# A change to a kernel

A Trainium2 kernel in Tile. Each change is traced through the code before it is run; then its result is given, and at the end why.

## The inputs

From the reference program:

~~~python
kernel_name = 'mk_prb_d2_jaxref_r4_18b752'
~~~

The reference program's inputs, by name, type and shape:

~~~text
L0_attn_x: float32 [8, 512, 256]
L0_attn_W_DKV: float32 [256, 64]
L0_attn_W_UK: float32 [64, 256]
L0_attn_W_UV: float32 [64, 256]
L0_attn_W_UQ: float32 [256, 256]
L0_attn_W_O: float32 [256, 256]
L0_ffn_w1_w: float32 [1024, 256]
L0_ffn_w1_s: float32 [1024]
L0_ffn_w2_w: float32 [1024, 256]
L0_ffn_w2_s: float32 [1024]
L0_ffn_h1_w: float32 [1024, 1024]
L0_ffn_h1_s: float32 [1024]
L0_ffn_h2_w: float32 [1024, 1024]
L0_ffn_h2_s: float32 [1024]
L0_ffn_w3_w: float32 [256, 1024]
L0_ffn_w3_s: float32 [256]
L1_attn_Wqkv: float32 [768, 256]
L1_attn_Wout: float32 [256, 256]
L1_attn_Wpos: float32 [16, 4]
L1_attn_coeffs: float32 [4, 101]
L1_ffn_controller: float32 [256, 16, 4]
L1_ffn_f1: float32 [256, 16, 4, 64]
L1_ffn_f2: float32 [16, 4, 64, 256]
L1_ffn_bias: float32 [16, 4, 64]
~~~

## The kernel

This version passes the check below. Parts that the changes do not touch are left out, as marked.

~~~python
from collections import deque
from contextlib import ExitStack
import numpy as np
import concourse.bass as bass
import concourse.tile as tile
from concourse import mybir
from concourse._compat import with_exitstack
from concourse.masks import make_identity
F32 = mybir.dt.float32
F32R = mybir.dt.float32r
I32 = mybir.dt.int32
BF16 = mybir.dt.bfloat16
AF = mybir.ActivationFunctionType
ALU = mybir.AluOpType
AX = mybir.AxisListType
PSUM = bass.MemoryType.PSUM
DRAM = bass.MemoryType.DRAM
P = 128
B, S, D = 8, 512, 256
NT = B * S // P
TPB = S // P
H, HD = 16, 16
LAT = 64
HID = 1024
NO = HID // P
NTAP, NFILT, RES = 101, 4, 128
ES, ESZ, NE = 64, 64, 16
SKEW = 896
BIG = 1e30
EPS = 1e-5
C_GM = 0
C_TIE = 8
C_REV = 24
C_CAUSAL = 152
C_AFTER = 664
C_ALL = 792
# ... lines 37 to 47 left out
    at = idx[None, :] - np.arange(NTAP)[:, None]
# ... lines 49 to 52 left out
def block_kernel(ctx: ExitStack, tc: tile.TileContext, a: dict, out: bass.AP):
    nc = tc.nc
    cpool = ctx.enter_context(tc.tile_pool(name="const", bufs=1))
    dram = ctx.enter_context(tc.tile_pool(name="dram", bufs=1, space=DRAM))
    turn = [0]
    def evacuate(dst, src):
        turn[0] ^= 1
        if turn[0]:
            nc.vector.tensor_copy(dst, src)
        else:
            nc.scalar.copy(dst, src)
    x = {}
    def fetch_x(pool, b, src):
        x[b] = pool.tile([P, TPB, D], F32, tag="x", name="x")
        nc.sync.dma_start(x[b], src[b * S : (b + 1) * S, :].rearrange("(t p) d -> p t d", p=P))
    def leave_x(b, dst):
        nc.sync.dma_start(dst[b * S : (b + 1) * S, :].rearrange("(t p) d -> p t d", p=P), x[b])
    x1d = dram.tile([B * S, D], F32, name="x1d")
    x2d = dram.tile([B * S, D], F32, name="x2d")
    xnd = dram.tile([B * P, 2 * S], F32, name="xnd")
    cst = cpool.tile([P, C_ALL], F32, name="cst")
    nc.scalar.dma_start(cst, a["cst"])
    ident = cpool.tile([P, P], F32, name="ident")
    make_identity(nc, ident)
    def load_k(pool, name, width, eng, k=D):
        t = pool.tile([P, k // P, width], F32, name=name)
        eng.dma_start(t, a[name].rearrange("(k p) n -> p k n", p=P))
        return t
    mv = cpool.tile([P, 2, NT, 2], F32, name="mv")
    rstd = cpool.tile([P, 2, NT], F32, name="rstd")
    def norm_stats(layer, b, pool):
        for t in range(TPB):
            st = pool.tile([P, 6], F32, tag="bn", name="bn")
            nc.vector.bn_stats(st, x[b][:, t, :])
            nc.vector.bn_aggr(mv[:, layer, b * TPB + t, :], st)
        ve = pool.tile([P, TPB], F32, tag="ve", name="ve")
        nc.vector.tensor_scalar_add(ve, mv[:, layer, b * TPB : (b + 1) * TPB, 1], EPS)
        sd = pool.tile([P, TPB], F32, tag="sd", name="sd")
        nc.scalar.activation(sd, ve, AF.Sqrt)
        r0 = pool.tile([P, TPB], F32, tag="r0", name="r0")
        nc.vector.reciprocal(r0, sd)
        r2 = pool.tile([P, TPB], F32, tag="r2", name="r2")
        nc.vector.tensor_mul(r2, r0, r0)
        nc.vector.tensor_mul(r2, r2, ve)
        nc.vector.tensor_scalar(r2, r2, -0.5, 1.5, ALU.mult, ALU.add)
        nc.vector.tensor_mul(rstd[:, layer, b * TPB : (b + 1) * TPB], r0, r2)
    def normalise(layer, b, t, dst):
        i = b * TPB + t
        nc.vector.tensor_scalar(
            dst, x[b][:, t, :], mv[:, layer, i, 0:1], rstd[:, layer, i : i + 1], ALU.subtract, ALU.mult
        )
    def transpose_tiles(srcs, dst, psum, tag):
        for i in range(0, len(srcs), 2):
            ps = psum.tile([P, 2, 2, P], F32, tag=tag, name="xT_ps")
            for j in range(2):
                for d in range(2):
                    nc.tensor.transpose(ps[:, d, j, :], srcs[i + j][:, d * P : (d + 1) * P], ident)
            evacuate(
                dst[:, :, i * P : (i + 2) * P],
                ps.rearrange("p d j q -> p d (j q)"),
            )
    ROW_M = 96
    identb = cpool.tile([P, P], BF16, name="identb")
    nc.vector.tensor_copy(identb, ident)
    after = cpool.tile([P, P], BF16, name="after")
    nc.vector.tensor_copy(after, cst[:, C_AFTER : C_AFTER + P])
    def split(pool, ps, scale, dst):
        hi = pool.tile([P, S], F32R, tag="hi", name="hi")
        nc.scalar.activation(hi, ps, AF.Copy, scale=scale)
        lo = pool.tile([P, S], F32R, tag="lo", name="lo")
        nc.vector.scalar_tensor_tensor(lo, ps, scale, hi.bitcast(F32), ALU.mult, ALU.subtract)
        rows = dst.rearrange("(h l i) t -> l h i t", l=2, i=HD)
        for part, t in enumerate((hi, lo)):
            nc.sync.dma_start(rows[part], t.bitcast(F32))
    class Attention:
        def __init__(self, st, causal, order, lag, stacks, bias_of, w_out, prep, done, cn_bufs):
            self.causal, self.order, self.lag, self.bias_of = causal, order, lag, bias_of
            self.w_out, self.prep, self.done = w_out, prep, done
            pool = lambda name, bufs, **k: st.enter_context(tc.tile_pool(name=name, bufs=bufs, **k))
            self.ps_s = pool("ps_s", 2, space=PSUM)
            self.ps_t = pool("ps_t", 3, space=PSUM)
            self.ps_c = pool("ps_c", 1, space=PSUM)
            self.ps_m = pool("ps_m", 2, space=PSUM)
            self.fixed = pool("stacks", 1)
            self.work = pool("aw", 2)
            self.pts = pool("pts", 10)
            self.prp = pool("prep", 2)
            self.cnp = pool("cn", cn_bufs)
            self.stacks = []
            for i in range(stacks):
                qs = self.fixed.tile([P, 4, S], F32R, name=f"qs{i}")
                ks = self.fixed.tile([P, 4, S], F32R, name=f"ks{i}")
                for t, v in ((qs, 0.0), (ks, -1.0)):
                    nc.gpsimd.memset(t[64:, :, :].bitcast(F32), 0.0)
                nc.gpsimd.memset(ks[ROW_M : ROW_M + 2, :, :].bitcast(F32), -1.0)
                self.stacks.append((qs, ks))
            self.vst = []
            for i in range(2 if causal else 1):
                v = self.fixed.tile([P, 4, TPB, 4, 2 * HD], F32, name=f"vst{i}")
                nc.gpsimd.memset(v, 1.0)
                self.vst.append(v)
            self.qd = {b: dram.tile([2 * D, S], F32, name=f"qd{int(causal)}{b}") for b in range(B)}
            self.kd = {b: dram.tile([2 * D, S], F32, name=f"kd{int(causal)}{b}") for b in range(B)}
            self.vd = {b: dram.tile([P, 4 * S], F32, name=f"vd{int(causal)}{b}") for b in range(B)}
            self.jobs = {}
            self.cn = {}
            self.tasks = deque()
        def keep_v(self, b, t, v_ps):
            nc.vector.tensor_copy(
                self.vst[b % len(self.vst)][:, :, t : t + 2, :, :HD].rearrange("p g j r e -> p j g r e"),
                v_ps.rearrange("p j (g r e) -> p j g r e", g=4, e=HD),
            )
        def leave_v(self, b):
            nc.sync.dma_start(self.vd[b], self.vst[b % len(self.vst)].rearrange("p g j r e -> p (g j r e)"))
        def load(self, t):
            if t >= len(self.order):
                return
            b, g = self.order[t]
            qs, ks = self.stacks[t % len(self.stacks)]
            rows = slice(g * 8 * HD, (g + 1) * 8 * HD)
            q = self.qd[b][rows, :].rearrange("(r p) t -> p r t", p=2 * HD)
            k = self.kd[b][rows, :].rearrange("(r p) t -> p r t", p=2 * HD)
            for i in range(2):
                nc.sync.dma_start(qs[32 * i : 32 * i + 32].bitcast(F32), q)
            nc.sync.dma_start(ks[0:32].bitcast(F32), k)
            nc.sync.dma_start(ks[32:48].bitcast(F32), k[16:32])
            nc.sync.dma_start(ks[48:64].bitcast(F32), k[0:16])
            v = self.work.tile([P, TPB, 4, 2 * HD], F32, tag="v", name="v", bufs=len(self.stacks))
            nc.sync.dma_start(v.rearrange("p j r e -> p (j r e)"), self.vd[b][:, g * S : (g + 1) * S])
            least = self.work.tile([P, TPB, 4], F32, tag="least", name="least", bufs=3)
            self.jobs[t] = {"qs": qs, "ks": ks, "v": v, "least": least, "p": {}}
        def first(self, s, r):
            t, c = divmod(s, 4)
            job = self.jobs[t]
            width = (c + 1) * P if self.causal else S
            n = max(width, 256)
            ps = self.ps_s.tile([P, S], F32, tag="s", name="s_ps")
            nc.tensor.matmul(
                ps[:, :n],
                lhsT=job["qs"][:ROW_M, r, c * P : (c + 1) * P],
                rhs=job["ks"][:ROW_M, r, :n],
                start=True,
                stop=True,
            )
            if self.causal:
                add = cst[:, C_CAUSAL + 384 - c * P : C_CAUSAL + S]
            else:
                add = self.bias_of(self.order[t][1], r, c)
            junk = self.work.tile([P, S], F32, tag="junk", name="junk")
            nc.vector.tensor_tensor_reduce(
                junk[:, :width], ps[:, :width], add, 1.0, 3e38, ALU.add, ALU.min, job["least"][:, c, r : r + 1]
            )
        def maxima(self, t):
            job = self.jobs[t]
            parts = self.work.tile([P, TPB, 2, 4], F32R, tag="parts", name="parts")
            nc.vector.tensor_copy(parts[:, :, 0, :], job["least"])
            nc.vector.tensor_tensor(parts[:, :, 1, :], job["least"], parts[:, :, 0, :].bitcast(F32), ALU.subtract)
            yield
            ps = self.ps_m.tile([8, S], F32, tag="m", name="m_ps")
            for c in range(TPB):
                nc.tensor.transpose(
                    ps[:, c * P : (c + 1) * P], parts[:, c].rearrange("p l r -> p (l r)").bitcast(F32), ident
                )
            rows = self.work.tile([8, S], F32R, tag="rows", name="rows")
            nc.scalar.copy(rows, ps)
            for part in range(2):
                nc.sync.dma_start(
                    job["qs"][ROW_M + part : ROW_M + part + 1].bitcast(F32), rows[4 * part : 4 * part + 4, :].bitcast(F32)
                )
            yield
        def second(self, n, r):
            t, j = divmod(n, 4)
            job = self.jobs[t]
            lo = j * P if self.causal else 0
            base = min(lo, 256)
            ps = self.ps_t.tile([P, S], F32, tag="t", name="t_ps")
            nc.tensor.matmul(
                ps[:, base:],
                lhsT=job["ks"][:, r, j * P : (j + 1) * P],
                rhs=job["qs"][:, r, base:],
                start=True,
                stop=not self.causal,
            )
            pt = self.pts.tile([P, S], F32, tag="pt", name="pt")
            src = ps
            if self.causal:
                nc.tensor.matmul(ps[:, lo : lo + P], lhsT=identb, rhs=after, start=False, stop=True)
            else:
                nc.vector.tensor_tensor(pt, ps, self.bias_of(self.order[t][1], r, j), ALU.add)
                src = pt
            nc.scalar.activation(pt[:, lo:], src[:, lo:], AF.Exp, scale=-1.0)
            job["p"][j, r] = pt
        def weigh(self, n):
            t, j = divmod(n, 4)
            job = self.jobs[t]
            lo = j * P if self.causal else 0
            if j == 0:
                job["ctx"] = self.ps_c.tile([P, S], F32, tag="c", name="ctx_ps")
            for r in range(4):
                nc.tensor.matmul(
                    job["ctx"][32 * r : 32 * r + 32, lo:],
                    lhsT=job["v"][:, j, r, :],
                    rhs=job["p"].pop((j, r))[:, lo:],
                    start=(j == 0),
                    stop=(j == 3),
                )
        def finish(self, t):
            b, g = self.order[t]
            cx = self.work.tile([P, S], F32, tag="cx", name="cx")
            nc.scalar.copy(cx, self.jobs[t]["ctx"])
            del self.jobs[t]
            yield
            tp = self.ps_m.tile([P, TPB, P], F32, tag="m", name="tp_ps")
            for c in range(TPB):
                nc.tensor.transpose(tp[:, c, :], cx[:, c * P : (c + 1) * P], ident)
            by_head = tp.rearrange("p c (r e) -> p c r e", e=2 * HD)
            inv = self.work.tile([P, TPB, 4], F32, tag="inv", name="inv")
            nc.vector.reciprocal(inv, by_head[:, :, :, HD])
            if b not in self.cn:
                self.cn[b] = self.cnp.tile([P, TPB, D], F32, tag="cn", name="cn")
            nc.vector.tensor_tensor(
                self.cn[b][:, :, g * 4 * HD : (g + 1) * 4 * HD].rearrange("p c (r e) -> p c r e", e=HD),
                by_head[:, :, :, :HD],
                inv.unsqueeze(3).to_broadcast([P, TPB, 4, HD]),
                ALU.mult,
            )
            yield
            if g < 3:
                return
            cn = self.cn.pop(b)
            cnT = self.work.tile([P, 2, S], F32, tag="cnT", name="cnT")
            for d in range(2):
                ps = self.ps_m.tile([P, S], F32, tag="m", name="ct_ps")
                for c in range(TPB):
                    nc.tensor.transpose(ps[:, c * P : (c + 1) * P], cn[:, c, d * P : (d + 1) * P], ident)
                nc.scalar.copy(cnT[:, d, :], ps)
                yield
            for c in range(0, TPB, 2):
                ps = self.ps_m.tile([P, 2, D], F32, tag="m", name="o_ps")
                for i in range(2):
                    for d in range(2):
                        nc.tensor.matmul(
                            ps[:, i, :],
                            lhsT=cnT[:, d, (c + i) * P : (c + i + 1) * P],
                            rhs=self.w_out[:, d, :],
                            start=(d == 0),
                            stop=(d == 1),
                        )
                nc.vector.tensor_add(x[b][:, c : c + 2, :], x[b][:, c : c + 2, :], ps)
                yield
            self.done(b)
        def run(self, extra):
            jobs = len(self.order)
            behind = deque()
            def advance(queue, n=1):
                for _ in range(n):
                    while queue:
                        try:
                            next(queue[0])
                            break
                        except StopIteration:
                            queue.popleft()
            for task in extra(-1):
                for _ in task:
                    pass
            self.load(0)
            for n in range(-self.lag, 4 * jobs + 3):
                s = n + self.lag
                if s < 4 * jobs and s % 4 == 0:
                    while self.tasks:
                        advance(self.tasks)
                    self.tasks.extend(extra(s // 4))
                if s < 4 * jobs and s % 4 == 1:
                    self.load(s // 4 + 1)
                for r in range(4):
                    if s < 4 * jobs:
                        self.first(s, r)
                    if 0 <= n < 4 * jobs:
                        self.second(n, r)
                    if r % 2:
                        advance(behind)
                    advance(self.tasks)
                if 0 <= n - 1 < 4 * jobs:
                    self.weigh(n - 1)
                    if n % 4 == 0:
                        behind.append(self.finish((n - 1) // 4))
                        advance(behind) if len(behind) == 1 else None
                if s < 4 * jobs and s % 4 == 3:
                    behind.appendleft(self.maxima(s // 4))
            while behind:
                advance(behind)
    def project(pool, psum, tag, lhs_of, rhs_of, nk, n_chunks):
        for m in range(n_chunks):
            ps = psum.tile([P, S], F32, tag=tag, name="proj_ps")
            for k in range(nk):
                nc.tensor.matmul(ps, lhsT=lhs_of(k, m), rhs=rhs_of(k), start=(k == 0), stop=(k == nk - 1))
            yield m, ps
    vbias = dram.tile([H, 2 * S], F32, name="vbias")
    with ExitStack() as layer0:
        wpool = layer0.enter_context(tc.tile_pool(name="ffw", bufs=1))
        scales = {}
        for name in ("s1", "s2", "sh1", "sh2"):
            scales[name] = wpool.tile([P, NO], F32, name=name)
            nc.gpsimd.dma_start(scales[name], a[name])
        s3 = wpool.tile([P, D], F32, name="s3")
        nc.gpsimd.dma_start(s3, a["s3"].partition_broadcast(P))
        ffw = (("w1T", D, HID), ("w2T", D, HID), ("h1T", HID, HID), ("h2T", HID, HID), ("w3T", HID, D))
        copied = {n: dram.tile([k, w], F32, name=f"{n}_c") for n, k, w in ffw}
        somed = dram.tile([P, 1], I32, name="somed")
        flag = wpool.tile([1, 1], I32, name="flag")
        def look_at_weights(pool):
            bits = pool.tile([P, HID], I32, name="bits")
            nc.vector.memset(bits, 0)
            for n, k, w in ffw:
                nc.scalar.dma_start(copied[n], a[n])
                rows = HID // w
                for r in range(0, k // P, rows):
                    st = pool.tile([P, rows, w], F32, tag="st", name="st", bufs=2)
                    nc.scalar.dma_start(st, a[n][r * P : (r + rows) * P, :].rearrange("(k p) n -> p k n", p=P))
                    nc.vector.tensor_tensor(
                        bits, bits, st.rearrange("p k n -> p (k n)").bitcast(I32), ALU.bitwise_or
                    )
                    yield
            some = pool.tile([P, 1], I32, name="some")
            nc.vector.tensor_single_scalar(bits, bits, 4095, ALU.bitwise_and)
            nc.vector.tensor_reduce(some, bits, AX.X, ALU.max)
            nc.sync.dma_start(somed, some)
            row = pool.tile([1, P], I32, name="row")
            nc.sync.dma_start(row, somed.rearrange("p o -> o p"))
            nc.vector.tensor_reduce(flag, row, AX.X, ALU.max)
            yield
        with ExitStack() as st:
            qkvw = st.enter_context(tc.tile_pool(name="qkvw", bufs=1))
            wdkv = load_k(qkvw, "wdkv", LAT, nc.scalar)
            wuq = load_k(qkvw, "wuq", D, nc.scalar)
            wuk = qkvw.tile([LAT, D], F32, name="wuk")
            nc.scalar.dma_start(wuk, a["wuk"])
            wuv = qkvw.tile([LAT, D], F32, name="wuv")
            nc.scalar.dma_start(wuv, a["wuv"])
            wo = load_k(qkvw, "wo", D, nc.scalar)
            xpool = st.enter_context(tc.tile_pool(name="x0", bufs=4))
            sp = st.enter_context(tc.tile_pool(name="setup", bufs=1))
            looks = look_at_weights(sp)
            coef = sp.tile([NFILT, NTAP], F32, name="coef")
            nc.gpsimd.dma_start(coef, a["coeffs"])
            wpos = sp.tile([NFILT, H], F32, name="wpos")
            nc.gpsimd.dma_start(wpos, a["wposT"])
            def bias_by_distance():
                t_ps = att.ps_m.tile([NTAP, H], F32, tag="m", name="t_ps")
                nc.tensor.matmul(t_ps, lhsT=coef, rhs=wpos, start=True, stop=True)
                taps = sp.tile([NTAP, H], F32, name="taps")
                nc.vector.tensor_scalar_mul(taps, t_ps, -1.0)
                yield
                for i in range(2):
                    half = slice(i * S, (i + 1) * S)
                    ramp = sp.tile([NTAP, S], F32, tag="ramp", name="ramp")
                    nc.gpsimd.dma_start(ramp, a["ramp"][:, half])
                    vb_ps = att.ps_m.tile([H, S], F32, tag="m", name="vb_ps")
                    nc.tensor.matmul(vb_ps, lhsT=taps, rhs=ramp, start=True, stop=True)
                    vb = sp.tile([H, S], F32, tag="vb", name="vb")
                    evacuate(vb, vb_ps)
                    nc.gpsimd.dma_start(vbias[:, half], vb)
                    yield
            def prep0(b):
                pool, psum = att.prp, att.ps_m
                fetch_x(xpool, b, a["x"])
                norm_stats(0, b, pool)
                xn = [pool.tile([P, D], F32, tag="xn", name="xn", bufs=4) for _ in range(TPB)]
                for t in range(TPB):
                    normalise(0, b, t, xn[t])
                yield
                xnT = pool.tile([P, 2, S], F32, tag="xnT", name="xnT")
                for i in range(0, TPB, 2):
                    transpose_tiles(xn[i : i + 2], xnT[:, :, i * P : (i + 2) * P], psum, "m")
                    yield
                nc.sync.dma_start(xnd[b * P : (b + 1) * P, :], xnT.rearrange("p k n -> p (k n)"))
                c_ps = psum.tile([LAT, S], F32, tag="m", name="c_ps")
                for k in range(2):
                    nc.tensor.matmul(c_ps, lhsT=wdkv[:, k, :], rhs=xnT[:, k, :], start=(k == 0), stop=(k == 1))
                ckv = pool.tile([LAT, S], F32, tag="ckv", name="ckv")
                evacuate(ckv, c_ps)
                yield
                for m, ps in project(
                    pool, psum, "m", lambda k, m: wuq[:, k, m * P : (m + 1) * P], lambda k: xnT[:, k, :], 2, 2
                ):
                    split(pool, ps, -(HD**-0.5), att.qd[b][2 * m * P : 2 * (m + 1) * P, :])
                    yield
                for m, ps in project(pool, psum, "m", lambda k, m: wuk[:, m * P : (m + 1) * P], lambda k: ckv, 1, 2):
                    split(pool, ps, 1.0, att.kd[b][2 * m * P : 2 * (m + 1) * P, :])
                    yield
                for t in range(0, TPB, 2):
                    v_ps = psum.tile([P, 2, D], F32, tag="m", name="v_ps")
                    for j in range(2):
                        nc.tensor.matmul(
                            v_ps[:, j, :], lhsT=ckv[:, (t + j) * P : (t + j + 1) * P], rhs=wuv, start=True, stop=True
                        )
                    att.keep_v(b, t, v_ps)
                    yield
                att.leave_v(b)
            def extra0(t):
                if t < 0:
                    return [prep0(0)]
                more = []
                if t % 4 == 0 and t // 4 + 1 < B:
                    more.append(prep0(t // 4 + 1))
                if t == 2:
                    more.append(bias_by_distance())
                if t % 4 in (2, 3):
                    more.append(iter([next(looks, None) for _ in range(2)]))
                return more
            att = Attention(
                st, True, [(b, g) for b in range(B) for g in range(4)], 7, 4, None, wo, None, lambda b: leave_x(b, x1d), 2
            )
            att.run(extra0)
            for _ in looks:
                pass
        def feed_forward(fast):
            WT = F32R if fast else F32
            with ExitStack() as st:
                wp = st.enter_context(tc.tile_pool(name="ffm", bufs=1))
                xin = st.enter_context(tc.tile_pool(name="ffx", bufs=2))
                hid = st.enter_context(tc.tile_pool(name="hid", bufs=2))
                tmp = st.enter_context(tc.tile_pool(name="fft", bufs=2))
                ps_f = st.enter_context(tc.tile_pool(name="ps_f", bufs=6, space=PSUM))
                ps_o = st.enter_context(tc.tile_pool(name="ps_o", bufs=2, space=PSUM))
                xT = {}
                def fetch(b):
                    xT[b] = xin.tile([P, 2, S], F32, tag="xT", name="xT")
                    nc.sync.dma_start(xT[b].rearrange("p k n -> p (k n)"), xnd[b * P : (b + 1) * P, :])
                    fetch_x(xin, b, x1d)
                fetch(0)
                ws = {}
                for n, k, w in ffw:
                    ws[n] = wp.tile([P, k // P, w], WT, name=f"{n}_m")
                    src = (copied[n] if fast else a[n]).rearrange("(k p) n -> p k n", p=P)
                    dst = ws[n].bitcast(F32) if fast else ws[n]
                    for q in range(0, k // P, 2):
                        nc.sync.dma_start(dst[:, q : q + 2, :], src[:, q : q + 2, :])
                def parts(t, k, value):
                    if not fast:
                        return
                    nc.vector.tensor_copy(t[0][:, k, :], value)
                    nc.vector.tensor_tensor(t[1][:, k, :], value, t[0][:, k, :].bitcast(F32), ALU.subtract)
                def hidden(n):
                    if fast:
                        return [hid.tile([P, n, S], F32R, tag=f"h{n}{i}", name=f"h{n}{i}") for i in range(2)]
                    return [hid.tile([P, n, S], F32, tag=f"h{n}", name=f"h{n}")]
                def product(ps, pairs):
                    for i, (l, r) in enumerate(pairs):
                        nc.tensor.matmul(ps, lhsT=l, rhs=r, start=(i == 0), stop=(i == len(pairs) - 1))
                for b in range(B):
# ... lines 504 to 512 left out
                    def place(t, o):
                        return tmp.tile([P, S], F32, tag="hf", name="hf") if fast else t[0][:, o, :]
                    for o in range(NO):
                        cols = slice(o * P, (o + 1) * P)
                        gate = ps_f.tile([P, S], F32, tag="f", name="gate")
                        product(gate, [(ws["w1T"][:, k, cols], p[:, k, :]) for k in range(2) for p in xs])
                        val = ps_f.tile([P, S], F32, tag="f", name="val")
                        product(val, [(ws["w2T"][:, k, cols], p[:, k, :]) for k in range(2) for p in xs])
                        sg = tmp.tile([P, S], F32, tag="sg", name="sg")
# ... lines 522 to 525 left out
                    for w, sc in (("h1T", "sh1"), ("h2T", "sh2")):
                        hb = hidden(NO)
                        for o in range(NO):
                            cols = slice(o * P, (o + 1) * P)
                            ps = ps_f.tile([P, S], F32, tag="f", name="hid_ps")
# ... lines 531 to 535 left out
                    for t in range(TPB):
                        rows = slice(t * P, (t + 1) * P)
                        ps = ps_o.tile([P, D], F32, tag="o", name="ffo")
                        product(ps, [(p[:, k, rows], ws["w3T"][:, k, :]) for k in range(NO) for p in ha])
                        y = tmp.tile([P, D], F32, tag="y", name="y")
# ... lines 541 to 549 left out
    x3d = dram.tile([B * S, D], F32, name="x3d")
    xn1d = dram.tile([B * S, D], F32, name="xn1d")
    with ExitStack() as st:
        lpool = st.enter_context(tc.tile_pool(name="l1", bufs=1))
        xpool = st.enter_context(tc.tile_pool(name="x1", bufs=2))
        bpool = st.enter_context(tc.tile_pool(name="bias", bufs=2))
        skp = st.enter_context(tc.tile_pool(name="skew", bufs=1))
        wqkv = load_k(lpool, "wqkvT", 3 * D, nc.scalar)
        wout = load_k(lpool, "woutT", D, nc.scalar)
        bias = {}
        def build_bias(g):
            bias[g] = []
            for r in range(4):
                h = 4 * g + r
                sk = skp.tile([P, SKEW], F32, tag="sk", name="sk")
                row = vbias[h : h + 1, 0:1]
                nc.sync.dma_start(sk, bass.AP(row.tensor, row.offset, [[1, P], [1, SKEW]]))
                t = bpool.tile([P, SKEW], F32, tag=f"bias{r}", name=f"bias{r}")
                bias[g].append(t)
                for i in range(2):
                    cols = slice(i * (SKEW // 2), (i + 1) * (SKEW // 2))
                    ps = att1.ps_m.tile([P, SKEW // 2], F32, tag="m", name="b_ps")
                    nc.tensor.matmul(ps, lhsT=cst[:, C_REV : C_REV + P], rhs=sk[:, cols], start=True, stop=True)
                    evacuate(t[:, cols], ps)
                    yield
        def prep1(b):
            pool, psum = att1.prp, att1.ps_m
            fetch_x(xpool, b, x2d)
            xn = pool.tile([P, TPB, D], F32, tag="xn", name="xn", bufs=1)
            for t in range(TPB):
                normalise(1, b, t, xn[:, t, :])
            nc.sync.dma_start(xn1d[b * S : (b + 1) * S, :].rearrange("(t p) d -> p t d", p=P), xn)
            yield
            xt = pool.tile([P, 2, S], F32, tag="xt", name="xt", bufs=1)
            for i in range(0, TPB, 2):
                transpose_tiles([xn[:, i + j, :] for j in range(2)], xt[:, :, i * P : (i + 2) * P], psum, "m")
                yield
            for kind, dst, scale in ((0, att1.qd, -(HD**-0.5)), (1, att1.kd, 1.0)):
                for m, ps in project(
                    pool,
                    psum,
                    "m",
                    lambda k, m: wqkv[:, k, kind * D + m * P : kind * D + (m + 1) * P],
                    lambda k: xt[:, k, :],
                    2,
                    2,
                ):
                    split(pool, ps, scale, dst[b][2 * m * P : 2 * (m + 1) * P, :])
                    yield
            for t in range(0, TPB, 2):
                v_ps = psum.tile([P, 2, D], F32, tag="m", name="v_ps")
                for j in range(2):
                    for k in range(2):
                        nc.tensor.matmul(
                            v_ps[:, j, :],
                            lhsT=xt[:, k, (t + j) * P : (t + j + 1) * P],
                            rhs=wqkv[:, k, 2 * D : 3 * D],
                            start=(k == 0),
                            stop=(k == 1),
                        )
                att1.keep_v(b, t, v_ps)
                yield
            att1.leave_v(b)
        def extra1(t):
            if t < 0:
                return [prep1(0), build_bias(0), prep1(1)]
            more = []
            if t + 2 < B:
                more.append(prep1(t + 2))
            if t % B == 1 and t // B < 3:
                more.append(build_bias(t // B + 1))
            if t >= 3 * B - 1 and t < 4 * B - 1:
                fetch_x(xpool, t - (3 * B - 1), x2d)
            return more
        att1 = Attention(
            st,
            False,
            [(b, g) for g in range(4) for b in range(B)],
            5,
            3,
            lambda g, r, c: bias[g][r][:, (TPB - 1 - c) * P : (TPB - 1 - c) * P + S],
            wout,
            None,
            lambda b: leave_x(b, x3d),
            B,
        )
        att1.run(extra1)
    NG = 64
    TT = 8
    NQ = 4
    QS = ES // NQ
    with ExitStack() as st:
        fpool = st.enter_context(tc.tile_pool(name="experts", bufs=1))
        xpool = st.enter_context(tc.tile_pool(name="x", bufs=B))
        work = st.enter_context(tc.tile_pool(name="mw", bufs=2))
        one = st.enter_context(tc.tile_pool(name="mw1", bufs=1))
        ps_a = st.enter_context(tc.tile_pool(name="ps_a", bufs=2, space=PSUM))
        ps_b = st.enter_context(tc.tile_pool(name="ps_b", bufs=6, space=PSUM))
        ctrl = load_k(fpool, "ctrl", ES, nc.scalar)
        fbias = fpool.tile([P, ES // 2], F32, name="fbias")
        nc.scalar.dma_start(fbias, a["fbias"])
        f1, f2 = [], []
        for qd in range(NQ):
            t1 = fpool.tile([P, 2, QS * ESZ], F32, tag=f"f1_{qd}", name=f"f1_{qd}")
            nc.sync.dma_start(
                t1, a["f1"][:, qd * QS * ESZ : (qd + 1) * QS * ESZ].rearrange("(k p) n -> p k n", p=P)
            )
            f1.append(t1)
            t2 = fpool.tile([P, QS // 2, D], F32, tag=f"f2_{qd}", name=f"f2_{qd}")
            nc.sync.dma_start(
# ... lines 660 to 662 left out
        def tok(ch, tt):
            return ch * 2 + tt // TPB, tt % TPB
        def route(ch):
            perm_ps = ps_a.tile([P, TT, ES], F32, tag="a", name="perm_ps")
            for i in range(2):
                xt = one.tile([P, 2, S], F32, tag="xt", name="xt")
                transpose_tiles([xn1[2 * ch + i][:, t, :] for t in range(TPB)], xt, ps_a, "a")
                l_ps = ps_b.tile([ES, S], F32, tag="b", name="l_ps")
# ... lines 671 to 674 left out
                lg = work.tile([ES, S // NE, NE], F32, tag="lg", name="lg")
# ... lines 676 to 681 left out
                top = work.tile([ES, S // NE], F32, tag="top", name="top")
                nc.vector.tensor_reduce(top, lg, AX.X, ALU.max)
                won = work.tile([ES, S // NE, NE], F32, tag="won", name="won")
# ... lines 685 to 692 left out
            perm = work.tile([P, TT, ES], F32, tag="perm", name="perm")
            evacuate(perm, perm_ps)
            return perm
        def gather(ch, qd, perm):
            sel = work.tile([P, 2, QS, NG], F32, tag="sel", name="sel")
            permT = work.tile([P, TT, P], F32, tag="permT", name="permT")
            for t0 in range(0, TT, 4):
                pt_ps = ps_a.tile([P, 4, P], F32, tag="a", name="pmT_ps")
                for t1 in range(t0, t0 + 4, 2):
                    g_ps = ps_b.tile([P, 2, 2, P], F32, tag="b", name="g_ps")
                    for j in range(2):
                        tt = t1 + j
                        b, t = tok(ch, tt)
                        bd = work.tile([P, 8, QS], F32, tag="bd", name="bd", bufs=4)
# ... lines 707 to 728 left out
        def up(qd, sel):
            u_ps = ps_b.tile([P, QS // 2, NG], F32, tag="b", name="u_ps")
# ... lines 731 to 740 left out
            inner = work.tile([P, QS // 2, NG], F32, tag="inner", name="inner")
# ... lines 742 to 749 left out
        def combine(ch, qd, inner, permT):
            down = work.tile([P, 2, NG, QS], F32, tag="down", name="down")
            for d in range(2):
                d_ps = [ps_b.tile([P, QS // 2, NG], F32, tag="b", name="d_ps") for _ in range(2)]
# ... lines 754 to 767 left out
            for t1 in range(0, TT, 2):
                i_ps = ps_b.tile([P, 2, D], F32, tag="b", name="i_ps")
# ... lines 770 to 776 left out
                rows = work.tile([P, 2, D], F32, tag="rows", name="rows")
                evacuate(rows, i_ps)
                y_ps = ps_b.tile([P, 2, D], F32, tag="b", name="y_ps")
# ... lines 780 to 790 left out
        for b in range(B):
            xn1[b] = fpool.tile([P, TPB, D], F32, tag=f"xn{b}", name=f"xn1_{b}")
# ... lines 793 to 796 left out
        for i, (ch, qd) in enumerate(units):
# ... lines 798 to 805 left out
def kernel(**inputs):
# ... lines 807 to 809 left out
    def columns(v):
        return v.reshape(-1, P).T
# ... lines 812 to 842 left out
    for name, v in laid.items():
        v = np.ascontiguousarray(v)
        arrays[f"in_{name}"] = v
        args[name] = nc.dram_tensor(f"in_{name}", v.shape, mybir.dt.from_np(v.dtype), kind="ExternalInput").ap()
    out = nc.dram_tensor("out_0", (B * S, D), F32, kind="ExternalOutput").ap()
# ... lines 848 to 852 left out
~~~

## The check

Each version is built for the chip and then run in the instruction-level simulator with its race detector on. The run must end, and the outputs must be finite and agree with the reference within bounds. A version can fail by a data race, a semaphore race, a deadlock, NaN or inf, wrong values, a read of memory that it has not written, or a refusal by the build. The simulator fills memory that was never written with NaN and refuses most reads of bytes that still belong to an earlier tile. Tile gives a tile its slot at its first write; tiles of one tag take their slots in the order in which the code first writes them, while other ready work may be reordered; a deadlock over slots is found when the kernel is built.

## Change 1, to the kernel above

~~~diff
--- before.py
+++ after.py
@@ -81,6 +81,9 @@
     mv = cpool.tile([P, 2, NT, 2], F32, name="mv")
     rstd = cpool.tile([P, 2, NT], F32, name="rstd")
     def norm_stats(layer, b, pool):
+        for _ in norm_steps(layer, b, pool):
+            pass
+    def norm_steps(layer, b, pool):
         for t in range(TPB):
             st = pool.tile([P, 6], F32, tag="bn", name="bn")
             nc.vector.bn_stats(st, x[b][:, t, :])
@@ -88,7 +91,9 @@
         ve = pool.tile([P, TPB], F32, tag="ve", name="ve")
         nc.vector.tensor_scalar_add(ve, mv[:, layer, b * TPB : (b + 1) * TPB, 1], EPS)
         sd = pool.tile([P, TPB], F32, tag="sd", name="sd")
+        yield
         nc.scalar.activation(sd, ve, AF.Sqrt)
+        yield
         r0 = pool.tile([P, TPB], F32, tag="r0", name="r0")
         nc.vector.reciprocal(r0, sd)
         r2 = pool.tile([P, TPB], F32, tag="r2", name="r2")
@@ -102,15 +107,20 @@
             dst, x[b][:, t, :], mv[:, layer, i, 0:1], rstd[:, layer, i : i + 1], ALU.subtract, ALU.mult
         )
     def transpose_tiles(srcs, dst, psum, tag):
+        for _ in transpose_steps(srcs, dst, psum, tag, evacuate):
+            pass
+    def transpose_steps(srcs, dst, psum, tag, evacuate):
         for i in range(0, len(srcs), 2):
             ps = psum.tile([P, 2, 2, P], F32, tag=tag, name="xT_ps")
             for j in range(2):
                 for d in range(2):
                     nc.tensor.transpose(ps[:, d, j, :], srcs[i + j][:, d * P : (d + 1) * P], ident)
+            yield
             evacuate(
                 dst[:, :, i * P : (i + 2) * P],
                 ps.rearrange("p d j q -> p d (j q)"),
             )
+            yield
     ROW_M = 96
     identb = cpool.tile([P, P], BF16, name="identb")
     nc.vector.tensor_copy(identb, ident)
@@ -124,6 +134,7 @@
         rows = dst.rearrange("(h l i) t -> l h i t", l=2, i=HD)
         for part, t in enumerate((hi, lo)):
             nc.sync.dma_start(rows[part], t.bitcast(F32))
+    ORDERED = {mybir.EngineType.PE, mybir.EngineType.DVE, mybir.EngineType.Activation}
     class Attention:
         def __init__(self, st, causal, order, lag, stacks, bias_of, w_out, prep, done, cn_bufs):
             self.causal, self.order, self.lag, self.bias_of = causal, order, lag, bias_of
@@ -213,6 +224,7 @@
                 nc.tensor.transpose(
                     ps[:, c * P : (c + 1) * P], parts[:, c].rearrange("p l r -> p (l r)").bitcast(F32), ident
                 )
+            yield True
             rows = self.work.tile([8, S], F32R, tag="rows", name="rows")
             nc.scalar.copy(rows, ps)
             for part in range(2):
@@ -265,6 +277,7 @@
             tp = self.ps_m.tile([P, TPB, P], F32, tag="m", name="tp_ps")
             for c in range(TPB):
                 nc.tensor.transpose(tp[:, c, :], cx[:, c * P : (c + 1) * P], ident)
+            yield True
             by_head = tp.rearrange("p c (r e) -> p c r e", e=2 * HD)
             inv = self.work.tile([P, TPB, 4], F32, tag="inv", name="inv")
             nc.vector.reciprocal(inv, by_head[:, :, :, HD])
@@ -285,6 +298,7 @@
                 ps = self.ps_m.tile([P, S], F32, tag="m", name="ct_ps")
                 for c in range(TPB):
                     nc.tensor.transpose(ps[:, c * P : (c + 1) * P], cn[:, c, d * P : (d + 1) * P], ident)
+                yield True
                 nc.scalar.copy(cnT[:, d, :], ps)
                 yield
             for c in range(0, TPB, 2):
@@ -298,12 +312,13 @@
                             start=(d == 0),
                             stop=(d == 1),
                         )
+                yield True
                 nc.vector.tensor_add(x[b][:, c : c + 2, :], x[b][:, c : c + 2, :], ps)
                 yield
             self.done(b)
         def run(self, extra):
             jobs = len(self.order)
-            behind = deque()
+            behind, urgent, held = deque(), deque(), [None]
             def advance(queue, n=1):
                 for _ in range(n):
                     while queue:
@@ -312,41 +327,50 @@
                             break
                         except StopIteration:
                             queue.popleft()
+            def close():
+                while held[0] or urgent or behind:
+                    queue = held[0] or urgent or behind
+                    try:
+                        held[0] = queue if next(queue[0]) else None
+                        return
+                    except StopIteration:
+                        queue.popleft()
+                        held[0] = None
             for task in extra(-1):
                 for _ in task:
                     pass
             self.load(0)
-            for n in range(-self.lag, 4 * jobs + 3):
+            for n in range(-self.lag, 4 * jobs + 1):
                 s = n + self.lag
                 if s < 4 * jobs and s % 4 == 0:
                     while self.tasks:
                         advance(self.tasks)
                     self.tasks.extend(extra(s // 4))
-                if s < 4 * jobs and s % 4 == 1:
+                if s < 4 * jobs and s % 4 == 2:
                     self.load(s // 4 + 1)
                 for r in range(4):
                     if s < 4 * jobs:
                         self.first(s, r)
                     if 0 <= n < 4 * jobs:
                         self.second(n, r)
-                    if r % 2:
-                        advance(behind)
+                    if r == 1 and 0 <= n - 1 < 4 * jobs:
+                        self.weigh(n - 1)
+                        if n % 4 == 0:
+                            behind.append(self.finish(n // 4 - 1))
+                    close()
                     advance(self.tasks)
-                if 0 <= n - 1 < 4 * jobs:
-                    self.weigh(n - 1)
-                    if n % 4 == 0:
-                        behind.append(self.finish((n - 1) // 4))
-                        advance(behind) if len(behind) == 1 else None
                 if s < 4 * jobs and s % 4 == 3:
-                    behind.appendleft(self.maxima(s // 4))
-            while behind:
-                advance(behind)
-    def project(pool, psum, tag, lhs_of, rhs_of, nk, n_chunks):
+                    urgent.append(self.maxima(s // 4))
+            while behind or urgent:
+                close()
+    def project(pool, psum, tag, lhs_of, rhs_of, nk, n_chunks, keep):
         for m in range(n_chunks):
             ps = psum.tile([P, S], F32, tag=tag, name="proj_ps")
             for k in range(nk):
                 nc.tensor.matmul(ps, lhsT=lhs_of(k, m), rhs=rhs_of(k), start=(k == 0), stop=(k == nk - 1))
-            yield m, ps
+            yield None
+            keep(m, ps)
+            yield None
     vbias = dram.tile([H, 2 * S], F32, name="vbias")
     with ExitStack() as layer0:
         wpool = layer0.enter_context(tc.tile_pool(name="ffw", bufs=1))
@@ -364,11 +388,12 @@
             bits = pool.tile([P, HID], I32, name="bits")
             nc.vector.memset(bits, 0)
             for n, k, w in ffw:
-                nc.scalar.dma_start(copied[n], a[n])
+                nc.gpsimd.dma_start(copied[n], a[n])
                 rows = HID // w
                 for r in range(0, k // P, rows):
                     st = pool.tile([P, rows, w], F32, tag="st", name="st", bufs=2)
-                    nc.scalar.dma_start(st, a[n][r * P : (r + rows) * P, :].rearrange("(k p) n -> p k n", p=P))
+                    nc.gpsimd.dma_start(st, a[n][r * P : (r + rows) * P, :].rearrange("(k p) n -> p k n", p=P))
+                    yield
                     nc.vector.tensor_tensor(
                         bits, bits, st.rearrange("p k n -> p (k n)").bitcast(I32), ALU.bitwise_or
                     )
@@ -400,6 +425,7 @@
             def bias_by_distance():
                 t_ps = att.ps_m.tile([NTAP, H], F32, tag="m", name="t_ps")
                 nc.tensor.matmul(t_ps, lhsT=coef, rhs=wpos, start=True, stop=True)
+                yield
                 taps = sp.tile([NTAP, H], F32, name="taps")
                 nc.vector.tensor_scalar_mul(taps, t_ps, -1.0)
                 yield
@@ -409,6 +435,7 @@
                     nc.gpsimd.dma_start(ramp, a["ramp"][:, half])
                     vb_ps = att.ps_m.tile([H, S], F32, tag="m", name="vb_ps")
                     nc.tensor.matmul(vb_ps, lhsT=taps, rhs=ramp, start=True, stop=True)
+                    yield
                     vb = sp.tile([H, S], F32, tag="vb", name="vb")
                     evacuate(vb, vb_ps)
                     nc.gpsimd.dma_start(vbias[:, half], vb)
@@ -416,36 +443,39 @@
             def prep0(b):
                 pool, psum = att.prp, att.ps_m
                 fetch_x(xpool, b, a["x"])
-                norm_stats(0, b, pool)
+                yield
+                yield from norm_steps(0, b, pool)
                 xn = [pool.tile([P, D], F32, tag="xn", name="xn", bufs=4) for _ in range(TPB)]
                 for t in range(TPB):
                     normalise(0, b, t, xn[t])
-                yield
+                    if t % 2:
+                        yield
                 xnT = pool.tile([P, 2, S], F32, tag="xnT", name="xnT")
                 for i in range(0, TPB, 2):
-                    transpose_tiles(xn[i : i + 2], xnT[:, :, i * P : (i + 2) * P], psum, "m")
-                    yield
+                    yield from transpose_steps(xn[i : i + 2], xnT[:, :, i * P : (i + 2) * P], psum, "m", evacuate)
                 nc.sync.dma_start(xnd[b * P : (b + 1) * P, :], xnT.rearrange("p k n -> p (k n)"))
                 c_ps = psum.tile([LAT, S], F32, tag="m", name="c_ps")
                 for k in range(2):
                     nc.tensor.matmul(c_ps, lhsT=wdkv[:, k, :], rhs=xnT[:, k, :], start=(k == 0), stop=(k == 1))
                 ckv = pool.tile([LAT, S], F32, tag="ckv", name="ckv")
+                yield
                 evacuate(ckv, c_ps)
                 yield
-                for m, ps in project(
-                    pool, psum, "m", lambda k, m: wuq[:, k, m * P : (m + 1) * P], lambda k: xnT[:, k, :], 2, 2
-                ):
-                    split(pool, ps, -(HD**-0.5), att.qd[b][2 * m * P : 2 * (m + 1) * P, :])
-                    yield
-                for m, ps in project(pool, psum, "m", lambda k, m: wuk[:, m * P : (m + 1) * P], lambda k: ckv, 1, 2):
-                    split(pool, ps, 1.0, att.kd[b][2 * m * P : 2 * (m + 1) * P, :])
-                    yield
+                yield from project(
+                    pool, psum, "m", lambda k, m: wuq[:, k, m * P : (m + 1) * P], lambda k: xnT[:, k, :], 2, 2,
+                    lambda m, ps: split(pool, ps, -(HD**-0.5), att.qd[b][2 * m * P : 2 * (m + 1) * P, :]),
+                )
+                yield from project(
+                    pool, psum, "m", lambda k, m: wuk[:, m * P : (m + 1) * P], lambda k: ckv, 1, 2,
+                    lambda m, ps: split(pool, ps, 1.0, att.kd[b][2 * m * P : 2 * (m + 1) * P, :]),
+                )
                 for t in range(0, TPB, 2):
                     v_ps = psum.tile([P, 2, D], F32, tag="m", name="v_ps")
                     for j in range(2):
                         nc.tensor.matmul(
                             v_ps[:, j, :], lhsT=ckv[:, (t + j) * P : (t + j + 1) * P], rhs=wuv, start=True, stop=True
                         )
+                    yield
                     att.keep_v(b, t, v_ps)
                     yield
                 att.leave_v(b)
@@ -458,14 +488,15 @@
                 if t == 2:
                     more.append(bias_by_distance())
                 if t % 4 in (2, 3):
-                    more.append(iter([next(looks, None) for _ in range(2)]))
+                    more.append(next(looks, None) for _ in range(8))
                 return more
             att = Attention(
-                st, True, [(b, g) for b in range(B) for g in range(4)], 7, 4, None, wo, None, lambda b: leave_x(b, x1d), 2
+                st, True, [(b, g) for b in range(B) for g in range(4)], 8, 4, None, wo, None, lambda b: leave_x(b, x1d), 2
             )
-            att.run(extra0)
-            for _ in looks:
-                pass
+            with tc.manual_schedule(engines=ORDERED):
+                att.run(extra0)
+                for _ in looks:
+                    pass
         def feed_forward(fast):
             WT = F32R if fast else F32
             with ExitStack() as st:
@@ -570,22 +601,28 @@
                     cols = slice(i * (SKEW // 2), (i + 1) * (SKEW // 2))
                     ps = att1.ps_m.tile([P, SKEW // 2], F32, tag="m", name="b_ps")
                     nc.tensor.matmul(ps, lhsT=cst[:, C_REV : C_REV + P], rhs=sk[:, cols], start=True, stop=True)
-                    evacuate(t[:, cols], ps)
+                    yield
+                    nc.scalar.copy(t[:, cols], ps)
                     yield
         def prep1(b):
             pool, psum = att1.prp, att1.ps_m
             fetch_x(xpool, b, x2d)
+            yield
+            yield
             xn = pool.tile([P, TPB, D], F32, tag="xn", name="xn", bufs=1)
             for t in range(TPB):
                 normalise(1, b, t, xn[:, t, :])
+                if t % 2:
+                    yield
             nc.sync.dma_start(xn1d[b * S : (b + 1) * S, :].rearrange("(t p) d -> p t d", p=P), xn)
             yield
             xt = pool.tile([P, 2, S], F32, tag="xt", name="xt", bufs=1)
             for i in range(0, TPB, 2):
-                transpose_tiles([xn[:, i + j, :] for j in range(2)], xt[:, :, i * P : (i + 2) * P], psum, "m")
-                yield
+                yield from transpose_steps(
+                    [xn[:, i + j, :] for j in range(2)], xt[:, :, i * P : (i + 2) * P], psum, "m", nc.scalar.copy
+                )
             for kind, dst, scale in ((0, att1.qd, -(HD**-0.5)), (1, att1.kd, 1.0)):
-                for m, ps in project(
+                yield from project(
                     pool,
                     psum,
                     "m",
@@ -593,9 +630,8 @@
                     lambda k: xt[:, k, :],
                     2,
                     2,
-                ):
-                    split(pool, ps, scale, dst[b][2 * m * P : 2 * (m + 1) * P, :])
-                    yield
+                    lambda m, ps: split(pool, ps, scale, dst[b][2 * m * P : 2 * (m + 1) * P, :]),
+                )
             for t in range(0, TPB, 2):
                 v_ps = psum.tile([P, 2, D], F32, tag="m", name="v_ps")
                 for j in range(2):
@@ -607,6 +643,7 @@
                             start=(k == 0),
                             stop=(k == 1),
                         )
+                yield
                 att1.keep_v(b, t, v_ps)
                 yield
             att1.leave_v(b)
@@ -616,7 +653,7 @@
             more = []
             if t + 2 < B:
                 more.append(prep1(t + 2))
-            if t % B == 1 and t // B < 3:
+            if t % B == 2 and t // B < 3:
                 more.append(build_bias(t // B + 1))
             if t >= 3 * B - 1 and t < 4 * B - 1:
                 fetch_x(xpool, t - (3 * B - 1), x2d)
@@ -625,7 +662,7 @@
             st,
             False,
             [(b, g) for g in range(4) for b in range(B)],
-            5,
+            6,
             3,
             lambda g, r, c: bias[g][r][:, (TPB - 1 - c) * P : (TPB - 1 - c) * P + S],
             wout,
@@ -633,7 +670,8 @@
             lambda b: leave_x(b, x3d),
             B,
         )
-        att1.run(extra1)
+        with tc.manual_schedule(engines=ORDERED):
+            att1.run(extra1)
     NG = 64
     TT = 8
     NQ = 4
~~~

### Trace

1. Diff in order.
   - `norm_steps` and `transpose_steps` become generators, with wrappers.
   - `ORDERED` names PE, DVE and Activation.
   - `maxima` and `finish` gain `yield True` while a `ps_m` tile (tag "m", 2 banks) is live.
   - `run` gains `close`, `urgent` and `held`. `load` moves to s%4==2, `weigh` moves inside r==1, and the range ends at 4*jobs.
   - `project` takes `keep`.
   - Weight DMAs move from scalar to gpsimd, with a yield before the OR.
   - `prep0`, `prep1`, `bias_by_distance` and `build_bias` get more yields.
   - `looks` advances 8 steps lazily.
   - Lags go 7→8 and 5→6; `build_bias` moves to t%8==2.
   - Both runs sit in `tc.manual_schedule(engines=ORDERED)`.

2. Wrappers and names. `norm_stats` and `transpose_tiles` exhaust their generators, so callers such as `route` still get all instructions. `transpose_steps` receives `evacuate` or `nc.scalar.copy`; both copy PSUM to SBUF in F32, which is legal. In `prep1` the lambdas read `kind`, `dst` and `scale` inside the `yield from` of that trip, so they see the right values.

3. If the three engines keep code order, does a slot's first write ever precede the release it needs? Take `ps_c` (bufs=1). `weigh` with j==0 of job k+1 sits at n=4(k+1)+1, r==1. The release is `nc.scalar.copy(cx, ...)`, the first step of `finish(k)`, appended at n=4(k+1), r==1. If that copy came later in code, PE would wait on Activation, whose earlier exps wait on PE.

4. Count of `close` steps: `maxima` 3; `finish` 3 for g<3 (the StopIteration costs no call). For g==3: copy, tp, multiply, 2×2 for cnT, 2×2 for o_ps, so 11. One job has 16 calls; the worst demand is 14.

5. Layer 0, lag 8: `maxima` is appended at the end of n=4k+3 and takes r=0,1,2 of the next n. The finish copy runs at r=3, before `weigh` at the next n's r=1. A g==3 finish then uses r=3 plus ten more calls, ending at the third following n, r=1, so `behind` is empty at the next append. Layer 1, lag 6: `maxima` is appended at the end of n=4k+1. `finish` was appended at n=4k, r=1 and copies at once. The eight consecutive g==3 jobs need 14 of 16 each. No backlog builds, so `ps_c` is released in code order.

6. Does `maxima(t)` write the qs rows before `second(4t,0)`? Layer 0: appended at n=4t-5, DMA at n=4t-4, r=2. Layer 1: appended at n=4t-3, leaving 8 closes at n=4t-2 and 4t-1. At most one held step plus 3 are needed. The write is traced first, so the read waits on it.

7. `ps_m`, two slots. `held` makes `close` finish the tile it opened before opening another. The task head does likewise: each matmul group, yield, evacuation, yield. One plus one live tile fits two slots. Could a drain (`while self.tasks`) collide with a held tile? `prep0` has 1+2+2+4+2+4+4+4=23 yields, so it does drain at the next s%4==0. In layer 0 that is the start of n%4==0, where `finish` has ended two calls earlier. In layer 1 it is the start of n%4==2, with `maxima` just appended and not begun; long finishes occur only from t=24, when tasks are empty. Even a held tile would leave a slot free.

8. Stacks. Layer 1: `load(t+1)` at s=4t+2 is n=4(t-1), overwriting job t-2, whose last `second` was n=4(t-2)+3. Layer 0 overwrites t-3 at n=4(t-2)+2, later still. Both WARs are traced after their readers.

9. The `v` slot in layer 1 (bufs=3) needs `weigh(4(t-2)+3)`, which is at n=4(t-1), r==1, after the load in code. Its first write is a sync DMA, and sync is not in `ORDERED`. Nothing on PE, DVE or Activation before that weigh reads the new v. The load and weigh stood in the same trip before the change too (s=4t+1, lag 5). As the first write is on sync and no ordered engine reads the new v before that weigh, no cycle arises through these engines.

10. Other slots. `pts`: 4 from n-1 plus 2 from n before `weigh`, 6 of 10, then at most 4. `x` in layer 1: the fetch at t=23+b waits on `leave_x(b-2)`, traced later. Both are sync DMAs, unordered here, and the DVE adds on x[b] come after those on x[b-2]. A strict order on sync would hang, but the set excludes it.

11. Bias, bufs=2. `build_bias(2)` starts at t=10: s=40, n=34. bias[0] was last read by `second(31)`, n=31. The old t=9 would start at s=36, n=30, before that read; the shift to 2 closes it. Readiness: g=1 is queued at t=2, drained by t=3, needed at t=8. For g=2, 16 yields in 16 advances end before t=11, needed at t=16.

12. Data before loads. `prep0(b+1)` is drained at t=4b+1; `load(4b+4)` occurs in t=4b+3. `prep1(2)` is drained at s=4, and its load is at s=6. `leave_v` runs in the draining call. `keep_v` in layer 1 waits on the preceding `leave_v` DMA, already traced.

13. `looks`: 22 tiles × 2 steps + 1 = 45 against 128 available, and any rest would be drained after `run`. `st` has 2 slots; each DVE OR follows its DMA, whose slot waits only on an earlier OR. F32 to F32 on gpsimd is a plain copy, legal for SWDGE. `flag` is written within the looks, before `feed_forward`.

14. Tail: n=4*jobs still runs `weigh(4*jobs-1)` at r==1 and appends the last finish; `while behind or urgent` empties it, including `self.done(b)`. Remaining tasks have over 50 advances and at most 8 steps.

15. Accumulation groups keep separate banks or quadrants. Yields fall after each group's stop, so no group is split. The name and engine set of `manual_schedule` are taken at face value.

16. The riskiest point is the `ps_c` release under fixed order, closed by `behind.append(self.finish(n // 4 - 1))` followed by `close()` with 14 of 16 calls used. No fault was found on printed lines; the remaining doubt is a slot cycle through the sync queue. A pass is forecast.

Verdict before the run: it passes the check (chance of passing: 80 in 100).

### Result

The version passed the check. It also gave the right result on a Trainium2 chip.

## Why change 1 passed

A near version deadlocked:

~~~text
DeadlockException: Deadlock detected!
Tile sk_17001 (needed by I-17002, InstDMACopy from kernel.py::597) is waiting for a slot of tag 'sk' (without tag= or offset=, a tile's tag is its name) of pool 'skew' (bufs=1); all of that tag's slots are held by sk_16943.
Tile x_20064 (needed by I-20065, InstDMACopy from kernel.py::67) is waiting for a slot of tag 'x' (without tag= or offset=, a tile's tag is its name) of pool 'x1' (bufs=2); all of that tag's slots are held by x_19678, x_19871.
[cut]
~~~

From that version to this one:

~~~diff
--- before.py
+++ after.py
@@ -654,5 +654,5 @@
             if t + 2 < B:
                 more.append(prep1(t + 2))
-            if t % B == 1 and t // B < 3:
+            if t % B == 2 and t // B < 3:
                 more.append(build_bias(t // B + 1))
             if t >= 3 * B - 1 and t < 4 * B - 1:
~~~

The point that decides between the two versions is the `bias{r}` pair of slots in layer 1. `bpool` has bufs=2, so `build_bias(2)` reuses the tiles of `bias[0]`, last read by `second(31, r)`. With `t % B == 2` it starts at t=10, s=40, n=34, after those reads in code order.

The near version's `t % B == 1` starts it at s=36, n=30. There the first `nc.scalar.copy(t[:, cols], ps)` waits for the DVE read in `second(31, 0)`, traced one n later. Activation keeps code order under `ORDERED`, so it stalls. The first `b_ps` and the m_ps of `maxima(8)` fill both `ps_m` slots, and both are released only by later or blocked Activation copies. The next `b_ps` matmul therefore stops PE before `second(31, 0)`: a cycle.

The message fits: `sk_17001` waits for `sk_16943` in a bufs=1 pool, likely because that matmul never reads the old sk. The x entry is likely downstream. The message names neither the bias tiles nor g. That later engine work may not overtake is a rule taken from `manual_schedule(engines=ORDERED)` and this message. The kernel before the change also had `t % B == 1`, but with lag 5, so s=36 was n=31 and the first bias write came after `second(31, 0)` in code order; it also had no manual schedule.

The trace in hindsight. The decisive step is 11: bias[0] last read at n=31, the t=9 start at n=30, the t=10 start at n=34. All three recount correctly. Step 16 ranks `ps_c` as the riskiest instead, and no step follows the cycle through the two `ps_m` slots.

Step 10, "the fetch at t=23+b waits on `leave_x(b-2)`": true only for b of 2 to 7; for b=0 and 1 the slots come from `prep1` tiles.

Step 15, "no group is split": the ctx group runs over four `weigh` calls with other work between; its own `ps_c` bank protects it. "Separate banks or quadrants": the two `v_ps` groups share a bank, one finished before the next.

The pass settles the doubt about `manual_schedule` and the sync-queue slot cycle for this build. Step 10's hang under an ordered sync is not run.

To carry over. When a change fixes code order on several engines and shifts lags, check for each rotating slot whose first write is on an ordered engine that this write comes after the last read of the old tile in code order (the `v` and `x` slots, first written by sync DMAs outside `ORDERED`, do not keep to this and still pass), and follow any stalled copy to the PSUM slots it should release.
